# Completion semaphores of the input-chunk loads in a fused Mamba and MoE layer (raw engine programs, two chunks loaded in the prologue)

A Trainium2 kernel in raw Bass, reviewed for correctness before it was run.

## The reference

~~~python
import numpy as np
import jax
import jax.numpy as jnp
def _softmax(x, axis=-1):
    return jax.nn.softmax(x, axis=axis)
def _gelu(x):
    return jax.nn.gelu(x, approximate=True)
def _silu(x):
    return jax.nn.silu(x)
def _sigmoid(x):
    return jax.nn.sigmoid(x)
def _layernorm(x, axis=-1, eps=1e-05):
    m = jnp.mean(x, axis=axis, keepdims=True)
    v = jnp.var(x, axis=axis, keepdims=True)
    return (x - m) / jnp.sqrt(v + eps)
def _scatter_add(tgt, idx, src, axis=0):
    return tgt.at[idx].add(src)
def _segment_sum(src, seg, n):
    return jax.ops.segment_sum(src, seg, n)
kernel_name = 'mk_seq_preln_d1_jaxref_r4_ef20d3'
def setup_inputs(seed: int=0):
    np.random.seed(seed)
    _w = jnp.asarray
    def _L0_attn_setup():
        import jax, jax.numpy as jnp
        import numpy as np
        B, L, DM, ED, N, R, K = (2, 256, 256, 512, 16, 64, 4)
        key = jax.random.key(seed)
        ks = jax.random.split(key, 8)
        s = 0.02
        x = jax.random.normal(ks[0], (B, L, DM), jnp.float32)
        in_proj_w = jax.random.normal(ks[1], (2 * ED, DM), jnp.float32) * s
        conv_w = jax.random.normal(ks[2], (ED, 1, K), jnp.float32) * 0.3
        x_proj_w = jax.random.normal(ks[3], (R + 2 * N, ED), jnp.float32) * s
        dt_proj_w = jax.random.normal(ks[4], (ED, R), jnp.float32) * R ** (-0.5)
        dt_proj_b = jax.random.uniform(ks[5], (ED,), jnp.float32, minval=-4.6, maxval=-2.3)
        A_log = jnp.log(jnp.tile(jnp.arange(1, N + 1, dtype=jnp.float32), (ED, 1)))
        D = jnp.ones((ED,), jnp.float32)
        out_proj_w = jax.random.normal(ks[6], (DM, ED), jnp.float32) * s
        return dict(x=x, in_proj_w=in_proj_w, conv_w=conv_w, x_proj_w=x_proj_w, dt_proj_w=dt_proj_w, dt_proj_b=dt_proj_b, A_log=A_log, D=D, out_proj_w=out_proj_w)
    _L0_attn_in = _L0_attn_setup()
    def _L0_ffn_setup():
        import jax, jax.numpy as jnp
        import numpy as np
        D_MODEL = 256
        EXPERT_DIM = 128
        N_EXPERTS = 8
        TOP_K = 2
        def _sq_relu(h):
            return jnp.square(jax.nn.relu(h))
        key = jax.random.key(seed)
        ks = jax.random.split(key, 6)
        s = 0.02
        x = jax.random.normal(ks[0], (2, 512, D_MODEL), dtype=jnp.float32)
        Ws1 = jax.random.normal(ks[1], (D_MODEL, EXPERT_DIM), dtype=jnp.float32) * s
        Ws2 = jax.random.normal(ks[2], (EXPERT_DIM, D_MODEL), dtype=jnp.float32) * s
        W1 = jax.random.normal(ks[3], (N_EXPERTS, D_MODEL, EXPERT_DIM), dtype=jnp.float32) * s
        W2 = jax.random.normal(ks[4], (N_EXPERTS, EXPERT_DIM, D_MODEL), dtype=jnp.float32) * s
        Wr = jax.random.normal(ks[5], (D_MODEL, N_EXPERTS), dtype=jnp.float32) * s
        return {'x': x, 'Ws1': Ws1, 'Ws2': Ws2, 'W1': W1, 'W2': W2, 'Wr': Wr}
    _L0_ffn_in = _L0_ffn_setup()
    _d = {'L0_attn_x': _L0_attn_in['x'], 'L0_attn_in_proj_w': _L0_attn_in['in_proj_w'], 'L0_attn_conv_w': _L0_attn_in['conv_w'], 'L0_attn_x_proj_w': _L0_attn_in['x_proj_w'], 'L0_attn_dt_proj_w': _L0_attn_in['dt_proj_w'], 'L0_attn_dt_proj_b': _L0_attn_in['dt_proj_b'], 'L0_attn_A_log': _L0_attn_in['A_log'], 'L0_attn_D': _L0_attn_in['D'], 'L0_attn_out_proj_w': _L0_attn_in['out_proj_w'], 'L0_ffn_Ws1': _L0_ffn_in['Ws1'], 'L0_ffn_Ws2': _L0_ffn_in['Ws2'], 'L0_ffn_W1': _L0_ffn_in['W1'], 'L0_ffn_W2': _L0_ffn_in['W2'], 'L0_ffn_Wr': _L0_ffn_in['Wr']}
    _x0 = _d['L0_attn_x']
    _d['L0_attn_x'] = jax.random.normal(jax.random.fold_in(jax.random.key(seed), 1), (8, 1024, 256), dtype=_x0.dtype)
    del _x0
    return _d
def reference(L0_attn_x, L0_attn_in_proj_w, L0_attn_conv_w, L0_attn_x_proj_w, L0_attn_dt_proj_w, L0_attn_dt_proj_b, L0_attn_A_log, L0_attn_D, L0_attn_out_proj_w, L0_ffn_Ws1, L0_ffn_Ws2, L0_ffn_W1, L0_ffn_W2, L0_ffn_Wr):
    def _L0_attn_ref(x, in_proj_w, conv_w, x_proj_w, dt_proj_w, dt_proj_b, A_log, D, out_proj_w):
        import jax, jax.numpy as jnp
        import numpy as np
        B, L, DM, ED, N, R, K = (2, 256, 256, 512, 16, 64, 4)
        xz = jnp.einsum('bld,ed->ble', x, in_proj_w)
        xp, z = (xz[..., :ED], xz[..., ED:])
        xc = jax.lax.conv_general_dilated(xp.transpose(0, 2, 1), conv_w, window_strides=(1,), padding=[(K - 1, 0)], feature_group_count=ED, dimension_numbers=('NCH', 'OIH', 'NCH'))
        xc = jax.nn.silu(xc.transpose(0, 2, 1))
        dBC = jnp.einsum('ble,fe->blf', xc, x_proj_w)
        dt, Bm, Cm = (dBC[..., :R], dBC[..., R:R + N], dBC[..., R + N:])
        delta = jax.nn.softplus(jnp.einsum('blr,er->ble', dt, dt_proj_w) + dt_proj_b)
        A = -jnp.exp(A_log)
        dA = jnp.exp(delta[..., None] * A)
        BX = delta[..., None] * Bm[:, :, None, :] * xc[..., None]
        def comb(c1, c2):
            a1, b1 = c1
            a2, b2 = c2
            return (a1 * a2, b1 * a2 + b2)
        _, hs = jax.lax.associative_scan(comb, (dA, BX), axis=1)
        y = jnp.einsum('blen,bln->ble', hs, Cm) + D * xc
        out = jnp.einsum('ble,de->bld', y * jax.nn.silu(z), out_proj_w)
        return out
    def _L0_ffn_ref(x, Ws1, Ws2, W1, W2, Wr):
        import jax, jax.numpy as jnp
        import numpy as np
        D_MODEL = 256
        EXPERT_DIM = 128
        N_EXPERTS = 8
        TOP_K = 2
        def _sq_relu(h):
            return jnp.square(jax.nn.relu(h))
        shape = x.shape
        xf = x.reshape(-1, D_MODEL)
        out_shared = _sq_relu(xf @ Ws1) @ Ws2
        logits = xf @ Wr
        top_vals, top_idx = jax.lax.top_k(logits, TOP_K)
        rw = jax.nn.softmax(top_vals.astype(jnp.float32), axis=-1).astype(x.dtype)
        onehot = jax.nn.one_hot(top_idx, N_EXPERTS, dtype=x.dtype)
        prob = jnp.einsum('tk,tke->te', rw, onehot)
        prob = jnp.trunc(prob)
        h = _sq_relu(jnp.einsum('td,edf->tef', xf, W1))
        y = jnp.einsum('tef,efd->ted', h, W2)
        out_routed = jnp.einsum('ted,te->td', y, prob)
        return (out_shared + out_routed).reshape(shape)
    x = L0_attn_x
    x = x + _L0_attn_ref(_layernorm(x, axis=-1), L0_attn_in_proj_w, L0_attn_conv_w, L0_attn_x_proj_w, L0_attn_dt_proj_w, L0_attn_dt_proj_b, L0_attn_A_log, L0_attn_D, L0_attn_out_proj_w)
    x = x + _L0_ffn_ref(_layernorm(x, axis=-1), L0_ffn_Ws1, L0_ffn_Ws2, L0_ffn_W1, L0_ffn_W2, L0_ffn_Wr)
    return x
_drawn_inputs = setup_inputs
def setup_inputs(seed=0):
    import zlib
    import numpy as np
    out = dict(_drawn_inputs(seed))
    spreads = {'L0_attn_D': (1.0, 0.2)}
    factors = {}
    for name, (base, spread) in spreads.items():
        noise = np.random.default_rng([zlib.crc32(name.encode()), seed]).standard_normal(out[name].shape)
        drawn = base * np.exp(spread * noise) if base else spread * noise
        out[name] = jnp.asarray(drawn.astype(out[name].dtype))
    for name, factor in factors.items():
        out[name] = (out[name] * factor).astype(out[name].dtype)
    return out
~~~

## The kernel before

This version failed with a semaphore race:

~~~text
SemaphoreRace: DVE (I-2828) waits for semaphore $102 s_x >= 16, which can be met by SP (I-52) (incremented it to 16) and also by SP (I-53) (incremented it to 32): on hardware the wait may pass after either.
~~~

Parts that the change does not touch are left out, as marked.

~~~python
from contextlib import ExitStack
import concourse.bass as bass
from concourse import mybir
F32 = mybir.dt.float32
I32 = mybir.dt.int32
ALU = mybir.AluOpType
ACT = mybir.ActivationFunctionType
P = 128
CH = 512
EPS = 1e-5
EXPS = "natural_log_exp_and_others"
BANK_A = {0: [("xp", 1, 0)], 2: [("trc", 2, 1)], 3: [("o", -2, 1)], 4: [("xp", 1, 1)], 7: [("z", 1, 0)],
          8: [("xp", 1, 2)], 12: [("xp", 1, 3)], 16: [("dbc", 1, 0)], 20: [("bt", 1, 0)], 24: [("z", 1, 2)],
          26: [("ut", 1, 0)], 28: [("yt", 0, 0)], 29: [("yt", 0, 1)], 30: [("z", 1, 3)]}
BANK_B = {1: [("trc", 2, 0)], 2: [("o", -2, 0)], 4: [("yt", -1, 3)], 5: [("ut", 0, 1)], 6: [("dt", 0, 2)],
          9: [("ut", 0, 2)], 10: [("res", -1, 0)], 14: [("res", -1, 1)], 16: [("dt", 0, 3)], 19: [("ut", 0, 3)],
          20: [("dt", 1, 0)], 22: [("otr", -1, 0)], 23: [("otr", -1, 1), ("z", 1, 1)], 24: [("hl", -1, 0)],
          26: [("hl", -1, 1)], 28: [("ht", -1, 0)], 29: [("yt", 0, 2)], 30: [("dt", 1, 1)]}
def bank_uses(places, n_chunks, steps, before):
    at = {u: i for i, u in enumerate(before)}
    for c in range(-1, n_chunks + 2):
        for s in range(steps):
# ... lines 23 to 26 left out
def mamba_moe(nc, x, in_wT, conv_w, x_wT, dt_wT, dt_b, A_log, D, out_wT, Ws1, Ws2, W1, W2, Wr, out):
    NB, L, DM = x.shape
    ED = out_wT.shape[0]
    N = A_log.shape[1]
    K = conv_w.shape[2]
    R = dt_wT.shape[0]
    F = Ws1.shape[1]
    NE = Wr.shape[1]
    G = ED // P
    KD = DM // P
    TB = CH // P
    HV = L // CH
    NQ = NB * HV
    FX = R + 2 * N
    Q = 2
    RT = 4
    KT = P // RT
    J = CH // P
    NP = N // Q
    S = G * NP
    NR = N // RT
    QC = G * NR
    DR, HR, XR, BR, UR = 6, 5, 6, 8, 2
    assert HV == 2 and KD == 2 and FX == 96 and N == 16 and F == P and G == 4 and S == 32
    x_v = x.rearrange("b (h t p) d -> (b h) p t d", h=HV, p=P)
    out_v = out.rearrange("b (h t p) d -> (b h) p t d", h=HV, p=P)
    c_dram = nc.dram_tensor("c_scratch", (HV, N, CH), F32, kind="Internal").ap()
    x2_dram = nc.dram_tensor("x2_scratch", (NQ, P, KD, CH), F32, kind="Internal").ap()
    a_use = bank_uses(BANK_A, NQ, S, [("trc", 0, 1)])
    b_use = bank_uses(BANK_B, NQ, S, [("trc", 0, 0)])
    def on(c):
        return 0 <= c < NQ
    with ExitStack() as ctx:
        def sb(name, shape, dt=F32):
            return ctx.enter_context(nc.sbuf_tensor(name, shape, dt))
        def pb(name, cols=512):
            return ctx.enter_context(nc.psum_tensor(name, [P, cols], F32))
        def sem(name):
            return ctx.enter_context(nc.semaphore(name))
        w_in = sb("w_in", [P, KD, 2 * ED])
        w_conv = sb("w_conv", [P, G, K])
        w_x = sb("w_x", [P, G, FX])
        w_dt = sb("w_dt", [FX + 1, ED])
        a_log = sb("a_log", [P, G, N])
        a_neg = sb("a_neg", [P, G, N])
        d_skip = sb("d_skip", [P, G])
        w_out = sb("w_out", [P, G, DM])
        w_hr = sb("w_hr", [P, KD, F + NE])
        w_s2 = sb("w_s2", [P, DM])
        ident = sb("ident", [P, P])
        mask = sb("mask", [P, KT])
        mhalf = sb("mhalf", [P, TB])
        minus = sb("minus", [P, TB])
        epsv = sb("epsv", [P, TB])
        halo0 = sb("halo0", [P, G, K - 1])
        ones = sb("ones", [P, 1])
        xt = sb("xt", [P, TB, DM])
        st = sb("st", [P, TB, 6])
        mv = sb("mv", [P, TB, 2])
        ve = sb("ve", [P, TB])
        rstd = sb("rstd", [P, TB])
        neg = sb("neg", [P, TB])
        shift = sb("shift", [P, TB])
        xnT = [sb(f"xnT{i}", [P, KD, CH]) for i in range(2)]
        xp = sb("xp", [P, G, K - 1 + CH])
        xc = sb("xc", [P, XR, CH])
        gate = [sb(f"gate{i}", [P, TB, ED]) for i in range(2)]
        dbc = sb("dbc", [FX + 1, CH])
        delta = sb("delta", [P, G, CH])
        u = sb("u", [P, UR, CH])
        uT = sb("uT", [P, G, J, P])
        bd = sb("bd", [P, BR, J, KT, RT])
        cb = sb("cb", [P, N, CH])
        da = sb("da", [P, DR, Q, CH])
        hs = sb("hs", [P, HR, Q, CH])
        hlast = sb("hlast", [P, G, N])
        ygT = sb("ygT", [P, G, CH])
        x1 = sb("x1", [P, TB, DM])
        st2 = sb("st2", [P, TB, 6])
        mv2 = sb("mv2", [P, TB, 2])
        ve2 = sb("ve2", [P, TB])
        rstd2 = sb("rstd2", [P, TB])
        neg2 = sb("neg2", [P, TB])
        shift2 = sb("shift2", [P, TB])
        x2n = sb("x2n", [P, TB, DM])
        x2T = sb("x2T", [P, KD, CH])
        h_tok = x2n[:, :, :].rearrange("p t d -> p (t d)")[:, 0:CH].rearrange("p (t f) -> p t f", t=TB)
        hT = x2n[:, :, :].rearrange("p t d -> p (t d)")[:, CH:2 * CH]
        top8 = sb("top8", [P, TB, 8])
        gap = sb("gap", [P, TB])
        gap_e = sb("gap_e", [P, TB])
        is_top = sb("is_top", [P, NQ, TB, NE])
        den = sb("den", [P, NQ, TB])
        prob = sb("prob", [P, NQ, TB, NE])
        any_p = sb("any_p", [P, 1])
        flag = sb("flag", [1, 1], I32)
        BX = pb("BX", RT * CH)
        Y = [pb("Y0"), pb("Y1")]
        PA, PB = pb("PA"), pb("PB")
        def x_in(c):
            return x2n if c == 1 else xt
        def bank_of(stage, c, i):
            if (stage, c, i) in a_use:
                return PA, a_use[stage, c, i], s_pa, s_pa_out
            return PB, b_use[stage, c, i], s_pb, s_pb_out
        s_win, s_wt, s_x, s_xr = sem("s_win"), sem("s_wt"), sem("s_x"), sem("s_xr")
        s_cst, s_cb, s_x2o, s_out = sem("s_cst"), sem("s_cb"), sem("s_x2o"), sem("s_out")
        s_const, s_ident, s_aneg, s_mask, s_wdt = (sem("s_const"), sem("s_ident"), sem("s_aneg"), sem("s_mask"),
                                                   sem("s_wdt"))
        s_da, s_bx, s_scan, s_hl, s_y0, s_hc, s_y, s_gm = (sem("s_da"), sem("s_bx"), sem("s_scan"), sem("s_hl"),
                                                           sem("s_y0"), sem("s_hc"), sem("s_y"), sem("s_gm"))
        s_pa, s_pa_out, s_pb, s_pb_out = sem("s_pa"), sem("s_pa_out"), sem("s_pb"), sem("s_pb_out")
        s_st, s_mv, s_ve, s_rs, s_neg, s_sh, s_xn = (sem("s_st"), sem("s_mv"), sem("s_ve"), sem("s_rs"),
                                                     sem("s_neg"), sem("s_sh"), sem("s_xn"))
        s_halo, s_xp, s_tap, s_xc, s_gate, s_abs, s_ex, s_ln, s_u, s_xcd, s_bd = (
            sem("s_halo"), sem("s_xp"), sem("s_tap"), sem("s_xc"), sem("s_gate"), sem("s_abs"), sem("s_ex"), sem("s_ln"), sem("s_u"),
            sem("s_xcd"), sem("s_bd"))
        s_res, s_st2, s_mv2, s_ve2, s_rs2, s_neg2, s_sh2, s_xn2 = (
            sem("s_res"), sem("s_st2"), sem("s_mv2"), sem("s_ve2"), sem("s_rs2"), sem("s_neg2"), sem("s_sh2"),
            sem("s_xn2"))
        s_max, s_ist, s_gap, s_ge, s_den, s_prob, s_relu, s_h = (
            sem("s_max"), sem("s_ist"), sem("s_gap"), sem("s_ge"), sem("s_den"), sem("s_prob"), sem("s_relu"),
            sem("s_h"))
        s_any, s_flag = sem("s_any"), sem("s_flag")
        r_w, r_x, r_acc, r_h, r_re, r_sq, r_y, r_add, r_out = (
            sem("r_w"), sem("r_x"), sem("r_acc"), sem("r_h"), sem("r_re"), sem("r_sq"), sem("r_y"), sem("r_add"),
            sem("r_out"))
        def pe_bx(e, m):
            c, i = divmod(m, QC)
            g, p = divmod(i, NR)
            e.wait_ge(s_scan, RT * m)
            if p == 0:
                _, n, _, out = bank_of("ut", c, g)
                e.wait_ge(out, n + 1)
            if g == 0:
                e.wait_ge(s_bd, NR * c + p + 1)
            for j in range(J):
                for q in range(RT):
                    rows = slice(q * KT, (q + 1) * KT)
                    mm = e.matmul(BX[:, q * CH + j * P:q * CH + (j + 1) * P], uT[rows, g, j, :],
                                  bd[rows, (NR * c + p) % BR, j, :, :].rearrange("p t n -> p (t n)"), start=True,
                                  stop=True, tile_position=(q * KT, 0))
            mm.then_inc(s_bx, 1)
        def pe_skip(e, c, g):
            m = G * c + g
            e.wait_ge(s_gm, max(0, m - 1))
            e.wait_ge(s_xcd, m + 1)
            for t in range(TB):
                mm = e.matmul(Y[m % 2][:, t * P:(t + 1) * P], xc[:, m % XR, t * P:(t + 1) * P], ident[:, :],
                              is_transpose=True, start=(t == 0), stop=False, skip_group_check=True)
            mm.then_inc(s_y0, 1)
        def pe_sum(e, k):
            c, i = divmod(k, S)
            g, p = divmod(i, NP)
            e.wait_ge(s_hc, k + 1)
            for q in range(Q):
                for t in range(TB):
                    mm = e.matmul(Y[(G * c + g) % 2][:, t * P:(t + 1) * P], hs[:, k % HR, q, t * P:(t + 1) * P],
                                  ident[:, :], is_transpose=True, start=False,
                                  stop=(p == NP - 1 and q == Q - 1), skip_group_check=True)
            mm.then_inc(s_y, 1)
        def pe_trc(e, c, kk):
            bank, n, done, out = bank_of("trc", c, kk)
            e.wait_ge(s_xn, c + 1)
            e.wait_ge(out, n)
            for t in range(TB):
                mm = e.transpose(bank[:, t * P:(t + 1) * P], x_in(c)[:, t, kk * P:(kk + 1) * P], ident[:, :])
            mm.then_inc(done, 1)
        def pe_xp(e, c, g):
            e.wait_ge(s_pa_out, max(a_use["xp", c, g], a_use["trc", c, 1] + 1))
            if g == 0:
                e.wait_ge(s_pb_out, b_use["trc", c, 0] + 1)
            for kk in range(KD):
                mm = e.matmul(PA[:, :], w_in[:, kk, g * P:(g + 1) * P], xnT[c % 2][:, kk, :], start=(kk == 0),
                              stop=(kk == KD - 1))
            mm.then_inc(s_pa, 1)
        def pe_z(e, c, t):
            bank, n, done, out = bank_of("z", c, t)
            e.wait_ge(out, n)
            for kk in range(KD):
                mm = e.matmul(bank[:, :], xnT[c % 2][:, kk, t * P:(t + 1) * P], w_in[:, kk, ED:2 * ED], start=(kk == 0),
                              stop=(kk == KD - 1))
            mm.then_inc(done, 1)
        def pe_dbc(e, c, part):
            if part == 0:
                e.wait_ge(s_pa_out, a_use["dbc", c, 0])
# ... lines 213 to 217 left out
        def pe_bt(e, c):
            e.wait_ge(s_pa_out, max(a_use["bt", c, 0], a_use["dbc", c, 0] + 1))
            for j in range(J):
                mm = e.transpose(PA[:, j * FX:(j + 1) * FX], dbc[0:FX, j * P:(j + 1) * P], ident[0:FX, 0:FX])
# ... lines 222 to 242 left out
        def pe_out(e, c, t, part=0):
            kk, t2 = divmod(t, 2)
            if t2 == 0:
                e.wait_ge(s_pb_out, max(b_use["res", c, kk], b_use["yt", c, G - 1] + 1))
                e.wait_ge(s_pa_out, a_use["yt", c, 1] + 1)
            for g in range(part * G // 2, G if part or t != 1 else G // 2):
                mm = e.matmul(PB[:, t2 * DM:(t2 + 1) * DM], ygT[:, g, t * P:(t + 1) * P], w_out[:, g, :],
                              start=(g == 0), stop=(g == G - 1))
# ... lines 251 to 258 left out
        def pe_hidden(e, c, kk):
            e.wait_ge(s_pb_out, max(b_use["hl", c, kk], b_use["otr", c, 1] + 1))
            for t2 in range(2):
                t = 2 * kk + t2
# ... lines 263 to 281 left out
        def tensor(e):
            e.wait_ge(s_ident, 1)
            pe_trc(e, 0, 0)
            pe_trc(e, 0, 1)
            e.wait_ge(s_win, 16)
            for c in range(-1, NQ + 2):
                for s in range(S):
# ... lines 289 to 291 left out
                    if on(c + 1):
# ... lines 293 to 296 left out
                        if c == -1 and s == 16:
                            e.wait_ge(s_wt, 16 * 10)
                            e.wait_ge(s_wdt, 2)
                            e.wait_ge(s_const, 7)
# ... lines 301 to 356 left out
        def act_exp(e, k):
            c, i = divmod(k, S)
            g, p = divmod(i, NP)
            e.wait_ge(s_scan, max(0, Q * (k - DR + 1)))
            if p == 0:
                _, n, _, out = bank_of("dt", c, g)
# ... lines 363 to 367 left out
        def act_norm(e, c):
            e.wait_ge(s_sh, c + 1)
            for t in range(TB):
                ins = e.activation(x_in(c)[:, t, :], x_in(c)[:, t, :], ACT.Identity, bias=shift[:, t:t + 1], scale=rstd[:, t:t + 1])
            ins.then_inc(s_xn, 1)
        def act_trc(e, c, kk):
# ... lines 374 to 378 left out
        def act_halo(e, c):
# ... lines 380 to 382 left out
            if c % HV == 0:
                e.activation(xp[:, :, 0:K - 1], halo0[:, :, :], ACT.Copy).then_inc(s_halo, 1)
            else:
                e.activation(xp[:, :, 0:K - 1], xp[:, :, CH:CH + K - 1], ACT.Copy).then_inc(s_halo, 1)
        def act_xp(e, c, g):
# ... lines 388 to 436 left out
        def act_ut(e, c, g):
            bank, n, done, out = bank_of("ut", c, g)
            e.wait_ge(done, n + 1)
            e.wait_ge(s_bx, max(0, QC * (c - 1) + NR * (g + 1)))
            e.activation(uT[:, g, :, :], bank[:, :].rearrange("p (j e) -> p j e", j=J), ACT.Copy).then_inc(out, 1)
        def act_yt(e, c, g):
# ... lines 443 to 475 left out
        def scalar(e):
# ... lines 477 to 480 left out
            act_trc(e, 0, 1)
            e.wait_ge(s_wt, 16 * 10)
            e.activation(a_neg[:, :, :], a_log[:, :, :], ACT.Exp).then_inc(s_aneg, 1)
            e.wait_ge(s_aneg, 1)
# ... lines 485 to 494 left out
                        if s == 20:
                            act_softplus(e, c + 1, 0)
                        if s == 30:
                            act_softplus(e, c + 1, 1)
                    if on(c):
                        if s == 6:
                            act_softplus(e, c, 2)
                        if s == 16:
                            act_softplus(e, c, 3)
                    if 0 <= k + DR - 1 < S * NQ:
                        act_exp(e, k + DR - 1)
                    if on(c + 1):
                        if s == 7:
                            act_z(e, c + 1, 0)
                        if s == 14:
                            act_silu_x(e, c + 1)
                        if s == 19:
                            act_dbc(e, c + 1)
                        if s == 24:
                            act_z(e, c + 1, 2)
                        if s == 26:
                            act_ut(e, c + 1, 0)
                    if on(c):
                        if s == 0:
                            act_skip(e, c, 0)
                        if s == 5:
                            act_ut(e, c, 1)
                            act_skip(e, c, 1)
                        if s == 9:
                            act_ut(e, c, 2)
                        if s == 12:
                            act_skip(e, c, 2)
                        if s == 19:
                            act_ut(e, c, 3)
                            act_skip(e, c, 3)
                        if s == 28:
                            act_yt(e, c, 0)
                        if s == 29:
                            act_yt(e, c, 1)
                            act_yt(e, c, 2)
                    if on(c - 1):
                        if s == 4:
                            act_yt(e, c - 1, 3)
                        if s == 20:
                            act_norm2(e, c - 1)
                        if s in (22, 23):
                            act_otr(e, c - 1, s - 22)
                        if s in (24, 26):
                            act_hidden(e, c - 1, s // 2 - 12)
                        if s == 28:
                            act_htr(e, c - 1)
                        if s == 30:
                            act_gap(e, c - 1)
                    if s == 23 and on(c + 1):
                        act_z(e, c + 1, 1)
                    if s == 27 and on(c + 3):
                        act_norm(e, c + 3)
                    if s == 30 and on(c + 1):
                        act_z(e, c + 1, 3)
                    if s == 0 and c == -1:
                        act_norm(e, 1)
                    if s in (1, 2) and on(c + 2):
                        act_trc(e, c + 2, s - 1)
                    if s == 2 and on(c):
                        act_silu_z(e, c)
        def dve_scan(e, k):
            c, i = divmod(k, S)
            g, p = divmod(i, NP)
            h = c % HV
            e.wait_ge(s_bx, k // 2 + 1)
            e.wait_ge(s_y, max(0, k - HR + 1))
            if h:
                e.wait_ge(s_hl, S * (c // HV) + i + 1)
            for q in range(Q):
                n = Q * p + q
                e.wait_ge(s_da, Q * k + q + 1)
                e.tensor_tensor_scan(hs[:, k % HR, q, :], da[:, k % DR, q, :],
                                     BX[:, :].rearrange("p (t n) -> p n t", n=RT)[:, n % RT, :],
                                     hlast[:, g, n:n + 1] if h else 0.0, ALU.mult, ALU.add).then_inc(s_scan, 1)
        def dve_stats(e, c, half):
            e.wait_ge(s_x, 16 * (c + 1))
            for t in (2 * half, 2 * half + 1):
                e.bn_stats(st[:, t, :], x_in(c)[:, t, :]).then_inc(s_st, 1)
        def dve_aggr(e, c):
            e.wait_ge(s_st, TB * (c + 1))
            e.wait_ge(s_sh, c)
            e.wait_ge(s_neg, c)
            for t in range(TB):
                e.bn_aggr(mv[:, t, :], st[:, t, :]).then_inc(s_mv, 1)
        def dve_tap(e, c, g, kk):
            m = G * c + g
            if kk == 0:
                e.wait_ge(s_tap, (K - 1) * m + 1)
                e.wait_ge(s_xp, m + 1)
            else:
                e.wait_ge(s_tap, (K - 1) * m + kk + 1)
            if kk < K - 2:
                e.scalar_tensor_tensor(out=PA[:, :], in0=xp[:, g, kk:kk + CH], scalar=w_conv[:, g, kk:kk + 1],
                                       in1=PA[:, :], op0=ALU.mult, op1=ALU.add).then_inc(s_tap, 1)
            else:
                e.wait_ge(s_y0, max(0, m - XR + 1))
                e.scalar_tensor_tensor(out=xc[:, m % XR, :], in0=xp[:, g, kk:kk + CH], scalar=w_conv[:, g, kk:kk + 1],
                                       in1=PA[:, :], op0=ALU.mult, op1=ALU.add).then_inc(s_pa_out, 1)
        def dve_stats2(e, c, kk):
            e.wait_ge(s_res, 2 * c + kk + 1)
            for t in (2 * kk, 2 * kk + 1):
                e.bn_stats(st2[:, t, :], x1[:, t, :]).then_inc(s_st2, 1)
        def dve_aggr2(e, c):
            e.wait_ge(s_st2, TB * (c + 1))
            e.wait_ge(s_sh2, c)
            for t in range(TB):
                e.bn_aggr(mv2[:, t, :], st2[:, t, :]).then_inc(s_mv2, 1)
        def dve_delta(e, c, g):
            m = G * c + g
            e.wait_ge(s_ln, m + 1)
            if c:
                e.wait_ge(s_da, Q * (S * (c - 1) + NP * (g + 1)))
                e.wait_ge(s_u, m - G + 1)
            bank, _, _, out = bank_of("dt", c, g)
            e.scalar_tensor_tensor(out=delta[:, g, :], in0=bank[:, :], scalar=0.0, in1=u[:, m % UR, :], op0=ALU.max,
                                   op1=ALU.add).then_inc(out, 1)
        def dve_bd(e, c, p):
            if p == 0:
                e.wait_ge(s_pa, a_use["bt", c, 0] + 1)
            if NR * c + p >= BR:
                cc, pp = divmod(NR * c + p - BR, NR)
                e.wait_ge(s_bx, QC * cc + NR * (G - 1) + pp + 1)
            lo = R + RT * p
            b_p = PA[:, 0:J * FX].rearrange("p (j f) -> p j f", j=J)[:, :, lo:lo + RT]
            e.tensor_tensor(
                bd[:, (NR * c + p) % BR, :, :, :],
                b_p.rearrange("p j (o n) -> p j o n", o=1).broadcast_to([P, J, KT, RT]),
                mask[:, :].rearrange("p (o t w) -> p o t w", o=1, w=1).broadcast_to([P, J, KT, RT]),
                ALU.mult).then_inc(s_bd, 1)
            if p == NR - 1:
                e.wait_ge(s_bd, NR * (c + 1))
                e.nop().then_inc(s_pa_out, 1)
        def dve_gate(e, c, g):
            m = G * c + g
            part = gate[c % 2][:, :, g * P:(g + 1) * P]
            e.wait_ge(s_y, S * c + NP * (g + 1))
            e.wait_ge(s_gate, c + 1)
            e.tensor_tensor(part, part, Y[m % 2][:, :].rearrange("p (t c) -> p t c", t=TB), ALU.mult).then_inc(s_gm, 1)
        def dve_residual(e, c, kk):
            e.wait_ge(s_xr, 16 * (c + 1))
            e.wait_ge(s_pb, b_use["res", c, kk] + 1)
            e.tensor_tensor(x1[:, 2 * kk:2 * kk + 2, :], x1[:, 2 * kk:2 * kk + 2, :],
                            PB[:, :].rearrange("p (t d) -> p t d", t=2), ALU.add).then_inc(s_pb_out, 1)
            e.wait_ge(s_pb_out, b_use["res", c, kk] + 1)
            e.nop().then_inc(s_res, 1)
        def dve_top(e, c, kk):
            e.wait_ge(s_pb, b_use["hl", c, kk] + 1)
            e.wait_ge(s_relu, 2 * c + kk + 1)
            e.wait_ge(s_gap, c)
            lg = PB[:, 0:2 * (F + NE)].rearrange("p (t f) -> p t f", t=2)[:, :, F:F + NE]
            for t2 in range(2):
                e.max(top8[:, 2 * kk + t2, :], lg[:, t2, :]).then_inc(s_max, 1)
            e.wait_ge(s_max, TB * c + 2 * (kk + 1))
            e.tensor_tensor(is_top[:, c, 2 * kk:2 * kk + 2, :], lg,
                            top8[:, 2 * kk:2 * kk + 2, 0:1].broadcast_to([P, 2, NE]), ALU.is_ge).then_inc(s_pb_out, 1)
        def dve_prob(e):
# ... lines 656 to 667 left out
        def vector(e):
# ... lines 669 to 676 left out
            dve_aggr(e, 1)
            e.wait_ge(s_wt, 16 * 10)
            e.memset(w_dt[R:FX, :], 0.0).then_inc(s_wdt, 1)
            e.memset(dbc[FX:FX + 1, :], 1.0).then_inc(s_wdt, 1)
# ... lines 681 to 734 left out
            e.tensor_reduce(any_p[:, :], prob[:, :, :, :].rearrange("p q t n -> p (q t n)"),
                            mybir.AxisListType.X, ALU.max).then_inc(s_any, 1)
            e.wait_ge(s_any, 2)
            e.tensor_scalar(flag[:, :], PA[0:1, 0:1], 1.0, None, ALU.min).then_inc(s_flag, 1)
        def pool_times_c(e, k):
            c, i = divmod(k, S)
            g, p = divmod(i, NP)
            e.wait_ge(s_scan, Q * (k + 1))
            if c % HV == 0:
                e.tensor_copy(hlast[:, g, Q * p:Q * p + Q], hs[:, k % HR, :, CH - 1]).then_inc(s_hl, 1)
                e.wait_ge(s_hl, S * (c // HV) + i + 1)
            if g == 0 and p % 2 == 0:
                e.wait_ge(s_cb, 16 * (NP // 2 * c + p // 2 + 1))
            e.tensor_tensor(hs[:, k % HR, :, :], hs[:, k % HR, :, :], cb[:, Q * p:Q * p + Q, :],
                            ALU.mult).then_inc(s_hc, 1)
        def pool_u(e, c, g):
            m = G * c + g
            _, n, _, out = bank_of("dt", c, g)
            e.wait_ge(out, n + 1)
            e.wait_ge(s_xc, m + 1)
            e.tensor_tensor(u[:, m % UR, :].rearrange("p (j q t) -> p q j t", j=J, q=RT),
                            delta[:, g, :].rearrange("p (q j t) -> p q j t", j=J, q=RT),
                            xc[:, m % XR, :].rearrange("p (q j t) -> p q j t", j=J, q=RT), ALU.mult).then_inc(s_u, 1)
        def pool_rstd(e, c):
            e.wait_ge(s_mv, TB * (c + 1))
            e.wait_ge(s_xn, c)
            e.tensor_tensor(ve[:, :], mv[:, :, 1], epsv[:, :], ALU.add).then_inc(s_ve, 1)
            e.tensor_tensor(neg[:, :], mv[:, :, 0], minus[:, :], ALU.mult).then_inc(s_neg, 1)
            e.wait_ge(s_ve, c + 1)
            e.tensor_tensor(rstd[:, :], ve[:, :], mhalf[:, :], ALU.pow).then_inc(s_rs, 1)
            e.wait_ge(s_neg, c + 1)
            e.wait_ge(s_rs, c + 1)
            e.tensor_tensor(shift[:, :], neg[:, :], rstd[:, :], ALU.mult).then_inc(s_sh, 1)
        def pool_rstd2(e, c):
            e.wait_ge(s_mv2, TB * (c + 1))
            e.wait_ge(s_xn2, c)
            e.tensor_tensor(ve2[:, :], mv2[:, :, 1], epsv[:, :], ALU.add).then_inc(s_ve2, 1)
            e.tensor_tensor(neg2[:, :], mv2[:, :, 0], minus[:, :], ALU.mult).then_inc(s_neg2, 1)
            e.wait_ge(s_ve2, c + 1)
            e.tensor_tensor(rstd2[:, :], ve2[:, :], mhalf[:, :], ALU.pow).then_inc(s_rs2, 1)
            e.wait_ge(s_neg2, c + 1)
            e.wait_ge(s_rs2, c + 1)
            e.tensor_tensor(shift2[:, :], neg2[:, :], rstd2[:, :], ALU.mult).then_inc(s_sh2, 1)
        def pool_gap(e, c):
            e.wait_ge(s_max, TB * (c + 1))
            e.wait_ge(s_ge, c)
            e.tensor_tensor(gap[:, :], top8[:, :, 1], top8[:, :, 0], ALU.subtract).then_inc(s_gap, 1)
        def gpsimd(e):
            e.memset(ident[:, :], 0.0).then_inc(s_const, 1)
            e.memset(halo0[:, :, :], 0.0).then_inc(s_const, 1)
            e.memset(mhalf[:, :], -0.5).then_inc(s_const, 1)
            e.memset(minus[:, :], -1.0).then_inc(s_const, 1)
            e.memset(epsv[:, :], EPS).then_inc(s_const, 1)
            e.memset(ones[:, :], 1.0).then_inc(s_const, 1)
            e.wait_ge(s_const, 6)
            e.affine_select(out=ident[:, :], in_=ident[:, :], compare_op=ALU.not_equal, fill=1.0, base=0,
                            pattern=[[-1, P]], channel_multiplier=1).then_inc(s_ident, 1)
            e.wait_ge(s_ident, 1)
            e.nop().then_inc(s_const, 1)
            pool_rstd(e, 0)
            pool_rstd(e, 1)
            for c in range(-1, NQ + 2):
                for s in range(S):
                    k = S * c + s
                    if on(c):
                        pool_times_c(e, k)
                        if s == 7:
                            pool_u(e, c, 2)
                        if s == 17:
                            pool_u(e, c, 3)
                    if on(c + 1):
                        if s == 21:
                            pool_u(e, c + 1, 0)
                        if s == 31:
                            pool_u(e, c + 1, 1)
                    if s == 19 and on(c - 1):
                        pool_rstd2(e, c - 1)
                    if s == 28 and on(c - 1):
                        pool_gap(e, c - 1)
                    if s == 25 and on(c + 3):
                        pool_rstd(e, c + 3)
        def sp_x(e, c):
            if c >= 2:
                e.wait_ge(s_pb, b_use["trc", c - 1 if c > 2 else 0, 0] + 1)
                e.wait_ge(s_pa, a_use["trc", c - 1 if c > 2 else 0, 1] + 1)
            e.dma_start(x_in(c)[:, :, :], x_v[c]).then_inc(s_x, 16)
        def sp_c(e, c):
            e.wait_ge(s_pa_out, a_use["dbc", c, 0] + 1)
            if c >= 2:
                e.wait_ge(s_cb, 16 * 4 * (c - 1))
            for q in range(RT):
                e.dma_start(c_dram[c % HV].rearrange("n (q j t) -> n q j t", j=J, q=RT)[:, q, :, :],
                            dbc[R + N:FX, :].rearrange("n (j q t) -> n q j t", j=J, q=RT)[:, q, :, :]).then_inc(s_cst, 16)
        def sp_cb(e, c, j):
            e.wait_ge(s_cst, 16 * RT * (c + 1))
            if on(c - 1):
                e.wait_ge(s_hc, S * (c - 1) + NP * (G - 1) + 2 * j + 2)
            if c or j:
                e.wait_ge(s_cb, 16 * (4 * c + j))
            e.dma_start(cb[:, 4 * j:4 * j + 4, :],
                        c_dram[c % HV, 4 * j:4 * j + 4, :].partition_broadcast(P)).then_inc(s_cb, 16)
        def sp_xr(e, c):
            if on(c - 1):
                e.wait_ge(s_out, 16 * c)
            e.dma_start(x1[:, :, :], x_v[c]).then_inc(s_xr, 16)
        def sp_x2(e, c):
            e.wait_ge(s_pb_out, b_use["otr", c, 1] + 1)
            e.dma_start(x2_dram[c], x2T[:, :, :]).then_inc(s_x2o, 16)
        def sp_out(e, c):
            e.wait_ge(s_pb_out, b_use["o", c, 0] + 1)
            e.wait_ge(s_pa_out, a_use["o", c, 1] + 1)
            e.dma_start(out_v[c], x1[:, :, :]).then_inc(s_out, 16)
        def sync(e):
            sp_x(e, 0)
            sp_x(e, 1)
            e.dma_start(w_in[:, :, :], in_wT.rearrange("(k p) e -> p k e", p=P)).then_inc(s_win, 16)
            e.dma_start(w_conv[:, :, :], conv_w.rearrange("(g p) o k -> p g (o k)", p=P)).then_inc(s_wt, 16)
            e.dma_start(a_log[:, :, :], A_log.rearrange("(g p) n -> p g n", p=P)).then_inc(s_wt, 16)
            e.dma_start(w_x[:, :, :], x_wT.rearrange("(g p) f -> p g f", p=P)).then_inc(s_wt, 16)
            e.dma_start(w_dt[0:R, :], dt_wT).then_inc(s_wt, 16)
            e.dma_start(w_dt[FX:FX + 1, :], dt_b.rearrange("(o e) -> o e", o=1)).then_inc(s_wt, 16)
            e.dma_start(d_skip[:, :], D.rearrange("(g p) -> p g", p=P),
                        allow_slow_non_contiguous=True).then_inc(s_wt, 16)
            e.dma_start(w_out[:, :, :], out_wT.rearrange("(g p) d -> p g d", p=P)).then_inc(s_wt, 16)
            e.dma_start(w_hr[:, :, 0:F], Ws1.rearrange("(k p) f -> p k f", p=P)).then_inc(s_wt, 16)
            e.dma_start(w_s2[:, :], Ws2).then_inc(s_wt, 16)
            e.dma_start(w_hr[:, :, F:F + NE], Wr.rearrange("(k p) e -> p k e", p=P)).then_inc(s_wt, 16)
            for c in range(-1, NQ + 2):
                for s in range(S):
                    if s == 1 and on(c):
                        sp_cb(e, c, 3)
                    if s == 3 and on(c + 3):
                        sp_x(e, c + 3)
                    if s == 4 and on(c - 2):
                        sp_out(e, c - 2)
                    if s == 5 and on(c - 1):
                        sp_xr(e, c - 1)
                    if s == 24 and on(c - 1):
                        sp_x2(e, c - 1)
                    if on(c + 1):
                        if s == 20:
                            sp_c(e, c + 1)
                        if s in (26, 28, 30):
                            sp_cb(e, c + 1, (s - 26) // 2)
        wr1 = cb[:, :, :].rearrange("p n t -> p (n t)")[:, 0:NE * KD * F].rearrange("p (e k f) -> p e k f", e=NE, k=KD)
        wr2 = cb[:, :, :].rearrange("p n t -> p (n t)")[:, NE * KD * F:NE * KD * F + NE * DM].rearrange(
            "p (e d) -> p e d", e=NE)
        def routed_sync(e):
            e.wait_ge(s_out, 16 * NQ)
            e.wait_ge(s_x2o, 16 * NQ)
            e.wait_ge(s_hc, S * NQ)
            e.dma_start(wr1, W1.rearrange("e (k p) f -> p e k f", p=P)).then_inc(r_w, 16)
            e.dma_start(wr2, W2.rearrange("e f d -> f e d")).then_inc(r_w, 16)
            for c in range(NQ):
                e.wait_ge(r_h, NE * c)
                e.dma_start(xnT[0][:, :, :], x2_dram[c]).then_inc(r_x, 16)
                e.wait_ge(r_out, 16 * c)
                e.dma_start(x1[:, :, :], out_v[c]).then_inc(r_acc, 16)
                e.wait_ge(r_add, TB * NE * (c + 1))
                e.dma_start(out_v[c], x1[:, :, :]).then_inc(r_out, 16)
            e.wait_ge(r_out, 16 * NQ)
        def routed_tensor(e):
            e.wait_ge(r_w, 32)
            for c in range(NQ):
                e.wait_ge(r_x, 16 * (c + 1))
                for i in range(NE):
# ... lines 901 to 964 left out
_INS = [("x", "L0_attn_x", None), ("in_wT", "L0_attn_in_proj_w", (1, 0)), ("conv_w", "L0_attn_conv_w", None),
# ... lines 966 to 969 left out
def kernel(**inputs):
# ... lines 971 to 976 left out
    for name, source, order in _INS:
        a = _np.asarray(inputs[source])
        a = _np.ascontiguousarray(a if order is None else a.transpose(order))
        arrays[f"in_{name}"] = a
        args[name] = nc.dram_tensor(f"in_{name}", a.shape, _mybir.dt.from_np(a.dtype), kind="ExternalInput").ap()
    shape = inputs["L0_attn_x"].shape
    out = nc.dram_tensor("out_0", tuple(shape), _mybir.dt.float32, kind="ExternalOutput").ap()
# ... lines 984 to 987 left out
~~~

## The change

The kernel loads input chunks 0 and 1 back to back in the prologue, chunk 0 into `xt` and chunk 1 into the still idle `x2n`, so that both can be normalised early. The change gives chunk 1's load its own semaphore `s_x1`, while chunk 0 and chunks 2 onward keep counting on `s_x`. `dve_stats` picks the semaphore by chunk. It waits for 16 on `s_x1` for chunk 1, and for `16 * max(c, 1)` on `s_x` otherwise, because `s_x` no longer counts chunk 1.

~~~diff
--- before.py
+++ after.py
@@ -128,9 +128,9 @@
         def bank_of(stage, c, i):
             if (stage, c, i) in a_use:
                 return PA, a_use[stage, c, i], s_pa, s_pa_out
             return PB, b_use[stage, c, i], s_pb, s_pb_out
-        s_win, s_wt, s_x, s_xr = sem("s_win"), sem("s_wt"), sem("s_x"), sem("s_xr")
+        s_win, s_wt, s_x, s_x1, s_xr = sem("s_win"), sem("s_wt"), sem("s_x"), sem("s_x1"), sem("s_xr")
         s_cst, s_cb, s_x2o, s_out = sem("s_cst"), sem("s_cb"), sem("s_x2o"), sem("s_out")
         s_const, s_ident, s_aneg, s_mask, s_wdt = (sem("s_const"), sem("s_ident"), sem("s_aneg"), sem("s_mask"),
                                                    sem("s_wdt"))
         s_da, s_bx, s_scan, s_hl, s_y0, s_hc, s_y, s_gm = (sem("s_da"), sem("s_bx"), sem("s_scan"), sem("s_hl"),
@@ -571,9 +571,9 @@
                 e.tensor_tensor_scan(hs[:, k % HR, q, :], da[:, k % DR, q, :],
                                      BX[:, :].rearrange("p (t n) -> p n t", n=RT)[:, n % RT, :],
                                      hlast[:, g, n:n + 1] if h else 0.0, ALU.mult, ALU.add).then_inc(s_scan, 1)
         def dve_stats(e, c, half):
-            e.wait_ge(s_x, 16 * (c + 1))
+            e.wait_ge(s_x1 if c == 1 else s_x, 16 * max(c, 1) if c != 1 else 16)
             for t in (2 * half, 2 * half + 1):
                 e.bn_stats(st[:, t, :], x_in(c)[:, t, :]).then_inc(s_st, 1)
         def dve_aggr(e, c):
             e.wait_ge(s_st, TB * (c + 1))
@@ -816,9 +816,9 @@
         def sp_x(e, c):
             if c >= 2:
                 e.wait_ge(s_pb, b_use["trc", c - 1 if c > 2 else 0, 0] + 1)
                 e.wait_ge(s_pa, a_use["trc", c - 1 if c > 2 else 0, 1] + 1)
-            e.dma_start(x_in(c)[:, :, :], x_v[c]).then_inc(s_x, 16)
+            e.dma_start(x_in(c)[:, :, :], x_v[c]).then_inc(s_x1 if c == 1 else s_x, 16)
         def sp_c(e, c):
             e.wait_ge(s_pa_out, a_use["dbc", c, 0] + 1)
             if c >= 2:
                 e.wait_ge(s_cb, 16 * 4 * (c - 1))
~~~

## The check

The check is the build for the chip, then a run in the instruction-level simulator with its race detector on. The run must end, and the outputs must be finite and agree with the reference within bounds. The ways it can end:

A. it passes
B. a data race: two accesses to the same memory (SBUF, PSUM or DRAM) that nothing orders, a PSUM bank conflict among them
C. a semaphore race: a wait that different increments can meet, or an increment or clear that is not ordered with a wait and can change what the wait sees
D. deadlock or hang: instructions wait on each other for ever, whether the build finds the cycle, the simulator stops, or the run times out
E. NaN or inf turns up in an output or on the way
F. wrong values: finite, but they differ from the reference by more than the check allows
G. a read of memory that was never written or still holds another tile's data, or an access out of bounds
H. the build refuses the kernel: no space, an operand or instruction that the hardware rules do not allow, or a check of the builder such as low-precision accumulation
I. the chip stops the program with an error

## The review, before the run

**Counts on `s_x` and `s_x1`.** NQ is 16. `sp_x` increments `s_x` for c = 0, 2, 3, …, 15, giving 16, 32, 48, …, 240. The wait in `dve_stats` evaluates to 16 for c=0, 32 for c=2, 48 for c=3 and 240 for c=15. `s_x1` gets one increment and is waited at 16. Both halves of each chunk wait on the same value. No other use of `s_x` is visible.

**Can a later load meet an earlier wait?** The Trainium skill's "DMA: Bandwidth & Descriptors" says two DMAs in flight on one semaphore can fill each other's count, and advises one semaphore per in-flight slot. The two loads that overlap now have separate semaphores.
- Load 2 waits for `b_use["trc", 0, 0] + 1` and `a_use["trc", 0, 1] + 1`. Those transposes follow `s_xn >= 1`, `s_sh >= 1`, `s_mv >= 4` and `s_st >= 4`, so they follow both chunk 0 waits.
- Load 3 waits for the transposes of chunk 2, which follow the waits at 32 by the same chain.
- Later chunks repeat this, so at most one `s_x` load is in flight.

**`xt` reuse.** Load c follows both transposes of the previous tenant. These follow ACT's in-place normalisation and the DVE statistics. Safe.

**`x2n` as chunk 1's buffer.** It is read by `dve_stats(1)`, rewritten by `act_norm(e, 1)` after `s_sh >= 2`, and read by PE at c=-1, steps 1 and 2. Its next writer is `act_norm2` for chunk 0, at c=1, s=20. That follows chunk 0's output matmuls, which come later in PE order. Safe.

**Small statistics buffers in the prologue.**
- `mv`: `dve_aggr(1)` waits `s_sh >= 1`, so Pool has read chunk 0's values.
- `ve`, `neg`, `rstd`, `shift`: `pool_rstd(1)` waits `s_xn >= 1`, after ACT read chunk 0's `rstd` and `shift`.
- `st`: `bn_stats` for chunk 1 overwrites what `bn_aggr` for chunk 0 read, both on DVE. `dve_stats` waits only on the load. Chunk 1's load no longer depends on chunk 0's transposes, so no semaphore in the shown functions orders this pair.

For `st` the order is DVE program order, a write after a read. The skill's "VectorE: DVE Perf Modes" documents stale data for same-engine read after write, which `s_st` covers. It does not report the reverse direction as unsafe.

The kernel does guard one such pair on Pool: `pool_times_c` waits on `s_hl` between its copy from `hs` and the in-place multiply. A stricter detector could therefore object to `st`. The prologue lines of `vector` are not shown and may contain a wait on `s_mv`. This place deserves the least trust.

**Deadlock.** PE's `trc(1, 0)` at c=-1, s=1 needs `act_norm(1)` from ACT's step 0. That needs `pool_rstd(1)`, then `dve_aggr(1)`, then `s_sh >= 1`. No edge runs back to PE step 1. SP's wait for load 2 needs only the prologue transposes. No cycle found.

**Other DMA semaphores.**
- `s_wt`: ten loads, and every visible wait is for the full 160.
- `s_cst`: four stores per chunk, waited at `16 * RT * (c + 1)` on SP before the next group is issued.
- `s_cb`: each broadcast waits for the previous one.
- `s_xr` and `s_out`: `sp_xr` waits `16 * c` on `s_out` before reloading `x1`, which makes them serial.
- `s_x2o`: the visible final wait is for the full total. The guard on `x2T` reuse lies in left-out lines.

**Rings.** `hs` (5) is gated by `s_y >= k - 4`, `da` (6) by `s_scan >= 2 * (k - 5)`, and `BX` by `s_scan >= 4 * m`. All are consistent.

**Build, layout and numerics.** About 71 semaphores starting near $100 stay below 256. Shapes, layouts and arithmetic are unchanged. All of `x2n` that chunk 1 reads is written by its load.

The remaining risk is the `st` pair and unchanged code that the earlier stop may have hidden.

A 0.60, B 0.16, C 0.09, D 0.04, E 0.01, F 0.06, G 0.02, H 0.01, I 0.01

Forecast: A

## The result

The version failed with a data race.

~~~text
RaceCondition: Single-core race (core 0)
WRITE(st) without proper synchronization with prior op READ(st) which is DVE instruction #6, but this WRITE is only synchronized with DVE instructions through #5.
Prior Instruction I-2836 : DVE BNStatsAggregate wait:S[s_neg]>=0 out=[dt.float32@mv_set:[[8, 128], [1, 2]]] in=[dt.float32@st_set:[[24, 128], [1, 6]]]  update:S[s_mv]++1
Current Instruction I-2841 : DVE BNStats wait:S[s_x1]>=16 out=[dt.float32@st_set:[[24, 128], [1, 6]]] in=[dt.float32@x2n_set:[[1024, 128], [1, 256]]]  update:S[s_st]++1
~~~

## The repair

A later version passed the same check. Against the failing version:

~~~diff
--- before.py
+++ after.py
@@ -566,18 +566,20 @@
             if h:
                 e.wait_ge(s_hl, S * (c // HV) + i + 1)
             for q in range(Q):
                 n = Q * p + q
                 e.wait_ge(s_da, Q * k + q + 1)
                 e.tensor_tensor_scan(hs[:, k % HR, q, :], da[:, k % DR, q, :],
                                      BX[:, :].rearrange("p (t n) -> p n t", n=RT)[:, n % RT, :],
                                      hlast[:, g, n:n + 1] if h else 0.0, ALU.mult, ALU.add).then_inc(s_scan, 1)
         def dve_stats(e, c, half):
+            if c:
+                e.wait_ge(s_mv, TB * c)
             e.wait_ge(s_x1 if c == 1 else s_x, 16 * max(c, 1) if c != 1 else 16)
             for t in (2 * half, 2 * half + 1):
                 e.bn_stats(st[:, t, :], x_in(c)[:, t, :]).then_inc(s_st, 1)
         def dve_aggr(e, c):
             e.wait_ge(s_st, TB * (c + 1))
             e.wait_ge(s_sh, c)
             e.wait_ge(s_neg, c)
             for t in range(TB):
                 e.bn_aggr(mv[:, t, :], st[:, t, :]).then_inc(s_mv, 1)
~~~

## Why

**The fault.** `st` is one buffer `[P, TB, 6]`, used again for every chunk. `dve_stats` writes it with `e.bn_stats(st[:, t, :], x_in(c)[:, t, :])`. `dve_aggr` reads it with `e.bn_aggr(mv[:, t, :], st[:, t, :])`. Both run on DVE. In the failing version `dve_stats` waits only for its input load, and no semaphore makes chunk 1's statistics wait until chunk 0's aggregation has read `st`.

**The two instructions.** The prior instruction, I-2836, carries `S[s_neg]>=0`. The line `e.wait_ge(s_neg, c)` gives 0 only for c=0, and it stands just before the loop over t. I-2836 is therefore the first `bn_aggr` of chunk 0. The current instruction, I-2841, carries `S[s_x1]>=16`, a wait that exists only for c=1, so it is a `bn_stats` of chunk 1. The prior instruction reads `st[:, 0, :]`. The write that meets those bytes is t=0, in the first half.

**How the message comes about.** `dve_aggr(e, 0)` waits for `s_st` >= 4, which is the completion of chunk 0's four `bn_stats`. The message's "only synchronized with DVE instructions through #5" puts the last covered instruction just before the first `bn_aggr`, #6; which instructions the numbering counts is not shown. By the message, no wait on DVE between there and I-2841 covers that `bn_aggr`. `s_x1` >= 16 proves only that chunk 1 has landed in `x2n`. That load has no wait of its own, because the waits in `sp_x` start at `if c >= 2`. Program order on DVE does not count as order for the detector.

**Origin.** The change did not create this gap. Before it, chunk 1's wait was `s_x` >= 32, which says nothing about the aggregation either. That version stopped on the semaphore race. Giving chunk 1 its own semaphore let the run go on to the next fault.

**Later chunks.** From c=3 on, the load itself brings the order. Load c waits for the transposes of chunk c-1. These need `s_xn` >= c, which follows `s_sh` >= c and `s_mv` >= 4c. For c=2 the load waits only for chunk 0's transposes, so that chain does not cover chunk 1's aggregation. Other waits in DVE's program may cover it, but its loop is left out. Whether c=2 would also have been reported is not settled.

**The repair.** The diff adds one wait, `if c: e.wait_ge(s_mv, TB * c)`, at the head of `dve_stats`. Each `bn_aggr` adds 1 to `s_mv`, four per chunk. For c=1 the wait is 4, which all four aggregations of chunk 0 must complete to reach. For chunk c it is 4c, all aggregations of chunks 0 to c-1. Every reader of the old contents has then finished before the write.

This is a real completion order, so it cures the pair and does not hide it. The waited instructions precede the waiter on DVE, as the passing run confirms by ending. For c >= 3 the wait is already implied, and the call for a chunk's second half repeats the first. The line with `s_x1` is context and unchanged, and no other line belongs to the repair.

## On a chip

Harm on a chip is not shown: both instructions sit in VectorE's queue, which the Trainium skill's "VectorE: DVE Perf Modes" and "PSUM — Partial Sum Buffer" pages describe as draining between operations (though an operation that is not held starts earlier) and strictly first in, first out. The stale data measured there is for a read after a write on the same engine; the write after a read found here is not measured, so on this evidence only the checker objects.

## The review in hindsight

The review found the exact pair, said that "no semaphore in the shown functions orders this pair", called it the place that "deserves the least trust", and still gave A 0.60 against B 0.16.

The step that went wrong is the weight put on "It does not report the reverse direction as unsafe." The sentence is true of the page, but a statement about the silicon was allowed to outweigh a question that the race detector decides. That detector asks for a completion wait, and the review itself cited code that pointed this way: `pool_times_c` puts `e.wait_ge(s_hl, S * (c // HV) + i + 1)` between a Pool read of `hs` and a Pool write of it, a write after a read on one engine. The lines left out of `vector` could have held a wait, so some doubt was fair.

"Chunk 1's load no longer depends on chunk 0's transposes" implies a new state. The diff leaves `if c >= 2` untouched, so the load had no such dependency before either. Seeing that would have shown an older gap that the earlier stop had hidden. The counts on `s_x` and `s_x1` were right.

## What to carry to other kernels

When a semaphore fault is repaired, the run may go further, so recheck every buffer the newly reached code reuses, including gaps that were there before. Under this race detector, program order on DVE did not order a write after an earlier read: for a single buffer used by successive chunks, check for a wait, direct or through a chain, that covers the last reader's completion. A wait for an input load proves that the input has landed, but not by itself that the compute instructions that read the old contents have finished: check what was waited for before the load was issued.
